# A change to a kernel

A Trainium2 kernel in Tile for eight cores. Each change is traced through the code before it is run; then its result is given, and at the end why.

## The inputs

From the reference program:

~~~python
kernel_name = 'mk_flamingo_gated_d2_seqx_r4_f70459'
~~~

The reference program's inputs, by name, type and shape, before any split over the cores:

~~~text
x: bfloat16 [4, 512, 256]
ctx_768: bfloat16 [4, 64, 192]
g_xattn: bfloat16 [2]
g_ffn: bfloat16 [2]
L0_xattn_Wq: bfloat16 [256, 256]
L0_xattn_bq: bfloat16 [256]
L0_xattn_Wk: bfloat16 [192, 256]
L0_xattn_bk: bfloat16 [256]
L0_xattn_Wv: bfloat16 [192, 256]
L0_xattn_bv: bfloat16 [256]
L0_xattn_Wo: bfloat16 [256, 256]
L0_xattn_bo: bfloat16 [256]
L0_ffn_Wg: bfloat16 [8, 256]
L0_ffn_bg: bfloat16 [8]
L0_ffn_w1: bfloat16 [8, 512, 256]
L0_ffn_w2: bfloat16 [8, 256, 256]
L1_xattn_w_q: bfloat16 [256, 1024]
L1_xattn_w_k: bfloat16 [192, 1024]
L1_xattn_w_v: bfloat16 [192, 1024]
L1_xattn_w_out: bfloat16 [1024, 256]
L1_xattn_b_out: bfloat16 [256]
L1_ffn_Win: bfloat16 [256, 64]
L1_ffn_bin_: bfloat16 [64]
L1_ffn_W1: bfloat16 [64, 16]
L1_ffn_b1: bfloat16 [64, 16]
L1_ffn_W2: bfloat16 [64, 16]
L1_ffn_b2: bfloat16 [64]
L1_ffn_Wout: bfloat16 [64, 256]
L1_ffn_bout: bfloat16 [256]
~~~

## The kernel

This version passes the check below.

~~~python
import concourse.bass as bass
import concourse.tile as tile
from concourse import mybir
from concourse.masks import make_identity
BF = mybir.dt.bfloat16
FH = mybir.dt.float16
F32 = mybir.dt.float32
AF = mybir.ActivationFunctionType
ALU = mybir.AluOpType
AX = mybir.AxisListType
CLAMP = 10000.0
EPS = 1e-5
REDO_ENGINES = (mybir.EngineType.PE, mybir.EngineType.DVE, mybir.EngineType.Activation, mybir.EngineType.Pool)
def input_shard_spec():
    return {
        "x": (("core_a", "core_b"), "hbm", None),
        "ctx_768": (("core_a", "core_b"), None, None),
    }
def kernel(tc: tile.TileContext, ins: dict, outs: list) -> None:
    nc = tc.nc
    out = outs[0]
    with (
        tc.sbuf_pool(name="cst", bufs=1) as cst,
        tc.sbuf_pool(name="wrk", bufs=3) as wrk,
        tc.psum_pool(name="ps", bufs=3) as psp,
        tc.psum_pool(name="pacc", bufs=1) as pacc,
    ):
        def ct(shape, dt=BF, name=None):
            return cst.tile(shape, dt, name=name + ("x" if ex[0] else ""))
        def wt(shape, dt=BF, name=None):
            return wrk.tile(shape, dt, name=f"{name}_{cur[0]}")
        cur = [0]
        ex = [False]
        def ps(dt=F32):
            return psp.tile([128, 512 if dt == F32 else 1024], dt, name="ps", tag=f"ps{cur[0]}")
        def pa():
            return pacc.tile([128, 512], F32, name="acc", tag=f"acc{cur[0]}")
        mm = nc.tensor.matmul
        row = lambda ap: ap.rearrange("(o n) -> o n", o=1)
        x_sb = ct([128, 2, 256], BF, "x_sb")
        nc.sync.dma_start(out=x_sb[:], in_=ins["x"].rearrange("b (t p) d -> p (b t) d", t=2))
        ctx_sb = ct([64, 192], BF, "ctx_sb")
        nc.scalar.dma_start(out=ctx_sb[:], in_=ins["ctx_768"].rearrange("b k c -> (b k) c"))
        wk0 = ct([96, 2, 256], BF, "wk0")
        nc.sync.dma_start(out=wk0[:], in_=ins["L0_xattn_Wk"].rearrange("(k p) n -> p k n", p=96))
        wq0 = ct([128, 2, 256], BF, "wq0")
        nc.sync.dma_start(out=wq0[:], in_=ins["L0_xattn_Wq"].rearrange("(k p) n -> p k n", p=128))
        bqk = ct([128, 2, 2], BF, "bqk")
        nc.scalar.dma_start(out=bqk[:, 1, :], in_=ins["L0_xattn_bk"].rearrange("(k p) -> p k", p=128))
        nc.scalar.dma_start(out=bqk[:, 0, :], in_=ins["L0_xattn_bq"].rearrange("(k p) -> p k", p=128))
        wv0 = ct([96, 2, 256], BF, "wv0")
        nc.sync.dma_start(out=wv0[:], in_=ins["L0_xattn_Wv"].rearrange("(k p) n -> p k n", p=96))
        rows = ct([1, 3, 256], BF, "rows")
        nc.scalar.dma_start(out=rows[:, 0, :], in_=row(ins["L0_xattn_bv"]))
        nc.scalar.dma_start(out=rows[:, 1, :], in_=row(ins["L0_xattn_bo"]))
        wo0 = ct([128, 2, 256], BF, "wo0")
        nc.sync.dma_start(out=wo0[:], in_=ins["L0_xattn_Wo"].rearrange("(k p) n -> p k n", p=128))
        g_sb = ct([128, 4], BF, "g_sb")
        wg = ct([128, 2, 8], BF, "wg")
        bgr = ct([1, 8], BF, "bgr")
        def loads_a():
            nc.gpsimd.dma_start(out=g_sb[:, 0:2], in_=row(ins["g_xattn"]).broadcast_to([128, 2]))
            nc.gpsimd.dma_start(out=g_sb[:, 2:4], in_=row(ins["g_ffn"]).broadcast_to([128, 2]))
            for k in range(2):
                nc.gpsimd.dma_start(out=wg[:, k, :], in_=ins["L0_ffn_Wg"][:, k * 128:(k + 1) * 128].rearrange("e p -> p e"))
            nc.gpsimd.dma_start(out=bgr[:], in_=row(ins["L0_ffn_bg"]))
        w1t = [ct([128, 2, 1024], BF, f"w1t{i}") for i in range(4)]
        w2t = [ct([128, 2, 512], BF, f"w2t{i}") for i in range(4)]
        w1f = ins["L0_ffn_w1"].rearrange("e f d -> (e f) d")
        w2f = ins["L0_ffn_w2"].rearrange("e d f -> (e d) f")
        for i in range(4):
            nc.sync.dma_start_transpose(out=w1t[i][:], in_=w1f[i * 1024:(i + 1) * 1024, :])
            nc.sync.dma_start_transpose(out=w2t[i][:], in_=w2f[i * 512:(i + 1) * 512, :])
        wq1t = ct([128, 8, 256], BF, "wq1t")
        nc.sync.dma_start_transpose(out=wq1t[:], in_=ins["L1_xattn_w_q"][:, :])
        wk1 = ct([96, 2, 1024], BF, "wk1")
        nc.sync.dma_start(out=wk1[:], in_=ins["L1_xattn_w_k"].rearrange("(k p) n -> p k n", p=96))
        wv1 = ct([96, 2, 1024], BF, "wv1")
        nc.sync.dma_start(out=wv1[:], in_=ins["L1_xattn_w_v"].rearrange("(k p) n -> p k n", p=96))
        wo1 = ct([128, 8, 256], BF, "wo1")
        nc.sync.dma_start(out=wo1[:], in_=ins["L1_xattn_w_out"].rearrange("(k p) n -> p k n", p=128))
        win = ct([128, 2, 64], BF, "win")
        nc.sync.dma_start(out=win[:], in_=ins["L1_ffn_Win"].rearrange("(k p) n -> p k n", p=128))
        w1s = ct([64, 16], BF, "w1s")
        e1 = ct([65, 64, 16], BF, "e1")
        nc.sync.dma_start(out=e1[64:65].rearrange("p m i -> p (m i)"), in_=ins["L1_ffn_b1"].rearrange("m i -> (m i)").rearrange("(o n) -> o n", o=1))
        wout = ct([65, 256], BF, "wout")
        nc.sync.dma_start(out=wout[0:64, :], in_=ins["L1_ffn_Wout"][:, :])
        nc.sync.dma_start(out=wout[64:65, :], in_=row(ins["L1_ffn_bout"]))
        cols64 = ct([64, 2], BF, "cols64")
        w2c = ct([128, 8], BF, "w2c")
        def loads_b():
            nc.gpsimd.dma_start(out=w2c[:], in_=ins["L1_ffn_W2"].rearrange("(c m) i -> (m i) c", c=8))
            nc.gpsimd.dma_start(out=w1s[:], in_=ins["L1_ffn_W1"][:, :])
            nc.gpsimd.dma_start(out=rows[:, 2, :], in_=row(ins["L1_xattn_b_out"]))
            nc.gpsimd.dma_start(out=cols64[:, 0:1], in_=ins["L1_ffn_bin_"].rearrange("(p o) -> p o", o=1))
            nc.gpsimd.dma_start(out=cols64[:, 1:2], in_=ins["L1_ffn_b2"].rearrange("(p o) -> p o", o=1))
        ones = ct([128, 128], BF, "ones")
        nc.vector.memset(ones[:], 1.0)
        eps = ct([128, 1], F32, "eps")
        nc.vector.memset(eps[:], EPS)
        ident = ct([128, 128], BF, "ident")
        make_identity(nc, ident[:])
        idh = ct([128, 128], FH, "idh")
        nc.vector.tensor_copy(idh[:], ident[:])
        m16 = ct([128, 8], BF, "m16")
        nc.gpsimd.affine_select(out=m16[:], in_=ones[:, :8], pattern=[[-16, 8]], compare_op=ALU.is_ge, fill=0.0, base=0, channel_multiplier=1)
        nc.gpsimd.affine_select(out=m16[:], in_=m16[:], pattern=[[16, 8]], compare_op=ALU.is_ge, fill=0.0, base=15, channel_multiplier=-1)
        iota8 = ct([128, 8], F32, "iota8")
        nc.gpsimd.iota(iota8[:], pattern=[[1, 8]], base=0, channel_multiplier=0, allow_small_or_imprecise_dtypes=True)
        mhalf = ct([128, 1], F32, "mhalf")
        nc.vector.memset(mhalf[:], -0.5)
        tg = ct([128, 4], F32, "tg")
        rs0 = ct([128, 2, 16, 1], F32, "rs0")
        rs1 = ct([128, 2, 16], BF, "rs1")
        tq = ct([128, 2], F32, "tq")
        blk = ct([128, 2], BF, "blk")
        nc.vector.memset(blk[:], 0.0)
        nc.vector.memset(blk[0:64, 0:1], 1.0)
        nc.vector.memset(blk[64:128, 1:2], 1.0)
        def gates():
            nc.scalar.activation(tg[:], g_sb[:], AF.Tanh)
            nc.vector.tensor_scalar(out=tq[:, 0:1], in0=tg[:, 2:3], scalar1=0.25, scalar2=None, op0=ALU.mult)
            nc.vector.tensor_scalar(out=tq[:, 1:2], in0=tg[:, 2:3], scalar1=-0.25, scalar2=None, op0=ALU.mult)
        def layernorm_T(xin, nm, dt):
            st = wt([128, 6], F32, "st")
            mv = wt([128, 2], F32, "mv")
            nc.vector.bn_stats(out=st[:], in_=xin)
            nc.vector.bn_aggr(out=mv[:], in_=st[:])
            rs = wt([128, 1], F32, "rs")
            nc.gpsimd.tensor_tensor(out=rs[:], in0=mv[:, 1:2], in1=eps[:], op=ALU.add)
            nc.gpsimd.tensor_tensor(out=rs[:], in0=rs[:], in1=mhalf[:], op=ALU.pow)
            y = wt([128, 256], dt, "y" + str(dt))
            yT = ct([128, 2, 128], dt, nm)
            nc.vector.tensor_scalar(out=y[:], in0=xin, scalar1=mv[:, 0:1], scalar2=rs[:], op0=ALU.subtract, op1=ALU.mult)
            p = ps(dt)
            for k in range(2):
                nc.tensor.transpose(p[:, k * 128:(k + 1) * 128], y[:, k * 128:(k + 1) * 128], (idh if dt == FH else ident)[:])
            nc.scalar.copy(yT[:].rearrange("p k t -> p (k t)"), p[:, :256])
            return yT
        ctxT = ct([96, 2, 2, 64], BF, "ctxT")
        p = ps(BF)
        for k in range(2):
            nc.tensor.transpose(p[:96, k * 64:(k + 1) * 64], ctx_sb[:, k * 96:(k + 1) * 96], ident[:64, :64])
        for r in range(2):
            nc.vector.tensor_copy(ctxT[:, :, r, :], p[:96, :128].rearrange("p (k n) -> p k n", k=2))
        k0T = ct([128, 2, 64], F32, "k0T")
        k0bd = ct([128, 2, 8, 64], FH, "k0bd")
        p = ps()
        for m in range(2):
            for k in range(2):
                mm(p[:, m * 64:(m + 1) * 64], lhsT=wk0[:, k, m * 128:(m + 1) * 128], rhs=ctxT[:, k, 0, :], start=k == 0, stop=k == 1)
        for m in range(2):
            nc.vector.tensor_scalar(out=k0T[:, m, :], in0=p[:, m * 64:(m + 1) * 64], scalar1=bqk[:, 1, m:m + 1], scalar2=0.25, op0=ALU.add, op1=ALU.mult)
            nc.vector.tensor_tensor(out=k0bd[:, m], in0=k0T[:, m, :].unsqueeze(1).broadcast_to([128, 8, 64]),
                                    in1=m16[:].unsqueeze(2).broadcast_to([128, 8, 64]), op=ALU.mult)
        v0x = ct([128, 8, 2, 17], FH, "v0x")
        nc.vector.memset(v0x[:], 0.0)
        p = ps()
        mm(p[:, :256], lhsT=ones[0:1, :128], rhs=rows[:, 0, :], start=True, stop=False)
        for k in range(2):
            mm(p[:, :256], lhsT=ctxT[:, k].rearrange("p a b -> p (a b)"), rhs=wv0[:, k, :], start=False, stop=k == 1)
        pv = p[:, :256].rearrange("p (i h d) -> p i h d", i=8, h=2)
        for hh in range(2):
            s = slice(hh * 64, hh * 64 + 64)
            nc.vector.tensor_copy(v0x[s, :, hh, 0:16], pv[s, :, hh, :])
            nc.vector.memset(v0x[s, :, hh, 16:17], 1.0)
        def softmax_rows(pscore, eT, clip):
            p3 = pscore[:].rearrange("p (h k) -> p h k", h=8)
            sc = wt([128, 8, 64], F32, "sc")
            if clip:
                nc.vector.tensor_scalar(out=sc[:], in0=p3, scalar1=CLAMP, scalar2=-CLAMP, op0=ALU.min, op1=ALU.max)
            else:
                nc.vector.tensor_copy(sc[:], p3)
            mx = wt([128, 8, 1], F32, "mx")
            nc.vector.tensor_reduce(out=mx[:], in_=sc[:], axis=AX.X, op=ALU.max)
            nc.vector.tensor_tensor(out=sc[:], in0=sc[:], in1=mx[:].broadcast_to([128, 8, 64]), op=ALU.subtract)
            nc.scalar.activation(sc[:], sc[:], AF.Exp)
            sm = wt([128, 8, 1], F32, "sm")
            nc.vector.tensor_reduce(out=sm[:], in_=sc[:], axis=AX.X, op=ALU.add)
            nc.vector.reciprocal(out=sm[:], in_=sm[:])
            pn = wt([128, 8, 64], BF, "pn")
            nc.vector.tensor_tensor(out=pn[:], in0=sc[:], in1=sm[:].broadcast_to([128, 8, 64]), op=ALU.mult)
            pt = ps(BF)
            for c in range(4):
                nc.tensor.transpose(pt[:, c * 128:(c + 1) * 128], pn[:, 2 * c:2 * c + 2, :].rearrange("p h k -> p (h k)"), ident[:])
            nc.vector.tensor_copy(eT, pt[:, :512])
        X1, X2, X3, ZT = {}, {}, {}, {}
        def l0(t):
            xin = x_sb[:, t, :]
            yT = layernorm_T(xin, f"y0T{t}", FH)
            qT = ct([128, 2, 128], FH, f"q0T{t}")
            p = ps()
            for m in range(2):
                for k in range(2):
                    mm(p[:, m * 128:(m + 1) * 128], lhsT=wq0[:, k, m * 128:(m + 1) * 128], rhs=yT[:, k, :], start=k == 0, stop=k == 1)
            for m in range(2):
                nc.scalar.activation(qT[:, m, :], p[:, m * 128:(m + 1) * 128], AF.Identity, bias=bqk[:, 0, m:m + 1])
            eT = ct([128, 8, 128], BF, f"e0T{t}")
            po = pa()
            for hf in range(2):
                p = ps()
                ej = eT[:, hf * 4:(hf + 1) * 4, :].rearrange("p c t -> p (c t)")
                if ex[0]:
                    mm(p[:], lhsT=qT[:, hf, :], rhs=k0bd[:, hf].rearrange("p h k -> p (h k)"), start=True, stop=True)
                    softmax_rows(p, ej, True)
                else:
                    for c in range(4):
                        mm(p[:, c * 128:(c + 1) * 128], lhsT=k0bd[:, hf, 2 * c:2 * c + 2, :].rearrange("p h k -> p (h k)"), rhs=qT[:, hf, :], start=True, stop=True)
                    nc.scalar.activation(ej, p[:], AF.Exp)
                for c in range(4):
                    i = hf * 4 + c
                    mm(po[:, i * 34:(i + 1) * 34], lhsT=eT[:, i, :], rhs=v0x[:, i].rearrange("p h d -> p (h d)"), start=True, stop=True)
            p17 = po[:, :272].rearrange("p (h d) -> p h d", d=17)
            rc = rs0[:, t]
            nc.vector.reciprocal(out=rc, in_=p17[:, :, 16:17])
            o = wt([128, 16, 16], FH, "o")
            nc.vector.tensor_tensor(out=o[:], in0=p17[:, :, 0:16], in1=rc.broadcast_to([128, 16, 16]), op=ALU.mult)
            pt = ps(FH)
            for k in range(2):
                nc.tensor.transpose(pt[:, k * 128:(k + 1) * 128], o[:, k * 8:(k + 1) * 8, :].rearrange("p h d -> p (h d)"), idh[:])
            oT = wt([128, 2, 128], FH, "oT")
            nc.scalar.copy(oT[:].rearrange("p k t -> p (k t)"), pt[:, :256])
            p = ps()
            mm(p[:, :256], lhsT=ones[0:1, :128], rhs=rows[:, 1, :], start=True, stop=False)
            for k in range(2):
                mm(p[:, :256], lhsT=oT[:, k, :], rhs=wo0[:, k, :], start=False, stop=k == 1)
            X1[t] = ct([128, 256], F32, f"x1{t}")
            nc.vector.scalar_tensor_tensor(out=X1[t][:], in0=p[:, :256], scalar=tg[:, 0:1], in1=xin, op0=ALU.mult, op1=ALU.add)
        CB = {}
        def router(t):
            zT = ZT[t] = layernorm_T(X1[t][:], f"zT{t}", FH)
            lg = ps()
            mm(lg[:, :8], lhsT=ones[0:1, :128], rhs=bgr[:], start=True, stop=False)
            for k in range(2):
                mm(lg[:, :8], lhsT=zT[:, k, :], rhs=wg[:, k, :], start=False, stop=k == 1)
            mx8 = wt([128, 8], F32, "mx8")
            nc.vector.max(out=mx8[:], in_=lg[:, :8])
            ix8 = wt([128, 8], mybir.dt.uint32, "ix8")
            nc.vector.max_index(out=ix8[:], in_max=mx8[:], in_values=lg[:, :8])
            fx = wt([128, 2], F32, "fx")
            nc.vector.tensor_copy(fx[:], ix8[:, 0:2])
            dl = wt([128, 1], F32, "dl")
            nc.vector.tensor_tensor(out=dl[:], in0=mx8[:, 0:1], in1=mx8[:, 1:2], op=ALU.subtract)
            th = wt([128, 1], F32, "thr")
            nc.scalar.activation(th[:], dl[:], AF.Tanh, scale=0.5)
            w01 = wt([128, 2], F32, "w01")
            nc.vector.tensor_scalar(out=w01[:, 0:1], in0=th[:], scalar1=tq[:, 0:1], scalar2=tq[:, 0:1], op0=ALU.mult, op1=ALU.add)
            nc.vector.tensor_scalar(out=w01[:, 1:2], in0=th[:], scalar1=tq[:, 1:2], scalar2=tq[:, 0:1], op0=ALU.mult, op1=ALU.add)
            c0 = wt([128, 2, 8], F32, "c0")
            for j in range(2):
                nc.vector.tensor_scalar(out=c0[:, j, :], in0=iota8[:], scalar1=fx[:, j:j + 1], scalar2=w01[:, j:j + 1], op0=ALU.is_equal, op1=ALU.mult)
            cmb = wt([128, 8], BF, "cmb")
            nc.vector.tensor_tensor(out=cmb[:], in0=c0[:, 0, :], in1=c0[:, 1, :], op=ALU.add)
            cb = CB[t] = ct([128, 8, 128], BF, f"cb{t}")
            for j in range(2):
                p = ps()
                for u in range(4):
                    e = 4 * j + u
                    mm(p[:, u * 128:(u + 1) * 128], lhsT=cmb[:, e:e + 1].broadcast_to([128, 128]), rhs=ident[:], start=True, stop=True)
                nc.scalar.copy(cb[:, 4 * j:4 * j + 4, :].rearrange("p u t -> p (u t)"), p[:])
        def moe(t):
            acc = pa()
            zT, cb = ZT[t], CB[t]
            for e in range(8):
                p = ps()
                for c in range(4):
                    for k in range(2):
                        col = (e % 2) * 512 + c * 128
                        mm(p[:, c * 128:(c + 1) * 128], lhsT=w1t[e // 2][:, k, col:col + 128], rhs=zT[:, k, :], start=k == 0, stop=k == 1)
                th = wt([128, 256], F32, "th")
                nc.scalar.activation(th[:], p[:, 0:256], AF.Tanh, scale=0.5)
                u = wt([128, 2, 128], BF, "u")
                nc.scalar.copy(u[:].rearrange("p c t -> p (c t)"), p[:, 256:512])
                nc.gpsimd.tensor_tensor(out=u[:], in0=u[:], in1=cb[:, e, :].unsqueeze(1).broadcast_to([128, 2, 128]), op=ALU.mult)
                s = wt([128, 256], BF, "s")
                nc.vector.scalar_tensor_tensor(out=s[:], in0=th[:], scalar=1.0, in1=p[:, 0:256], op0=ALU.add, op1=ALU.mult)
                a = wt([128, 256], BF, "a")
                nc.vector.tensor_tensor(out=a[:], in0=s[:], in1=u[:].rearrange("p c t -> p (c t)"), op=ALU.mult)
                for c in range(2):
                    mm(acc[:, :256], lhsT=a[:, c * 128:(c + 1) * 128], rhs=w2t[e // 2][:, c, (e % 2) * 256:(e % 2 + 1) * 256],
                       start=(e == 0 and c == 0), stop=(e == 7 and c == 1))
            X2[t] = ct([128, 256], F32, f"x2{t}")
            nc.vector.tensor_tensor(out=X2[t][:], in0=acc[:, :256], in1=X1[t][:], op=ALU.add)
        a1 = ct([128, 2, 1024], BF, "a1")
        vw1 = ct([128, 8, 256], BF, "vw1")
        w2bd = ct([128, 8, 64], BF, "w2bd")
        def pre1():
            k1bd = ct([128, 8, 2, 64], BF, "k1bd")
            v1bd = ct([128, 8, 2, 64], BF, "v1bd")
            for (bd, w, sc_) in ((k1bd, wk1, 0.125), (v1bd, wv1, 1.0)):
                nc.gpsimd.memset(bd[:], 0.0)
                p = ps()
                for i in range(8):
                    for k in range(2):
                        mm(p[:, i * 64:(i + 1) * 64], lhsT=w[:, k, i * 128:(i + 1) * 128], rhs=ctxT[:, k, 0, :], start=k == 0, stop=k == 1)
                p3 = p[:].rearrange("p (i n) -> p i n", i=8)
                for hh in range(2):
                    s = slice(hh * 64, hh * 64 + 64)
                    nc.scalar.activation(bd[s, :, hh, :], p3[s], AF.Copy, scale=sc_)
            for c in range(2):
                for h2 in range(2):
                    p = ps()
                    for i in range(4):
                        ii = h2 * 4 + i
                        mm(p[:, i * 128:(i + 1) * 128], lhsT=wq1t[:, ii, c * 128:(c + 1) * 128], rhs=k1bd[:, ii].rearrange("p h k -> p (h k)"), start=True, stop=True)
                    nc.vector.tensor_copy(a1[:, c, h2 * 512:(h2 + 1) * 512], p[:])
            for j in range(4):
                p = ps()
                for u in range(2):
                    i = 2 * j + u
                    mm(p[:, u * 256:(u + 1) * 256], lhsT=v1bd[:, i].rearrange("p h k -> p (h k)"), rhs=wo1[:, i, :], start=True, stop=True)
                nc.scalar.copy(vw1[:, 2 * j:2 * j + 2, :].rearrange("p u t -> p (u t)"), p[:])
            nc.gpsimd.affine_select(out=e1[:64], in_=w1s[:].unsqueeze(1).broadcast_to([64, 64, 16]), pattern=[[-1, 64], [0, 16]],
                                    compare_op=ALU.is_equal, fill=0.0, base=0, channel_multiplier=1)
            nc.gpsimd.affine_select(out=w2bd[:], in_=w2c[:].unsqueeze(2).broadcast_to([128, 8, 64]), pattern=[[128, 8], [-16, 64]],
                                    compare_op=ALU.is_ge, fill=0.0, base=0, channel_multiplier=1)
            nc.gpsimd.affine_select(out=w2bd[:], in_=w2bd[:], pattern=[[-128, 8], [16, 64]],
                                    compare_op=ALU.is_ge, fill=0.0, base=15, channel_multiplier=-1)
        def l1(t):
            yT = layernorm_T(X2[t][:], f"y1T{t}", BF)
            pT = ct([128, 8, 128], BF, f"p1T{t}")
            if ex[0]:
                for hf in range(2):
                    p = ps()
                    for k in range(2):
                        mm(p[:], lhsT=yT[:, k, :], rhs=a1[:, k, hf * 512:(hf + 1) * 512], start=k == 0, stop=k == 1)
                    softmax_rows(p, pT[:, hf * 4:(hf + 1) * 4, :].rearrange("p c t -> p (c t)"), False)
            else:
                eT = ct([128, 8, 128], BF, f"e1T{t}")
                psm = pa()
                for hf in range(2):
                    p = ps()
                    for c in range(4):
                        i = hf * 4 + c
                        for k in range(2):
                            mm(p[:, c * 128:(c + 1) * 128], lhsT=a1[:, k, i * 128:(i + 1) * 128], rhs=yT[:, k, :], start=k == 0, stop=k == 1)
                    nc.scalar.activation(eT[:, hf * 4:(hf + 1) * 4, :].rearrange("p c t -> p (c t)"), p[:], AF.Exp)
                    for c in range(4):
                        i = hf * 4 + c
                        mm(psm[:, 2 * i:2 * i + 2], lhsT=eT[:, i, :], rhs=blk[:], start=True, stop=True)
                with nc.allow_low_precision("softmax normaliser used as a matmul operand"):
                    nc.vector.reciprocal(out=rs1[:, t], in_=psm[:, :16])
                rcb = wt([128, 16, 64], BF, "rcb")
                nc.vector.tensor_copy(rcb[:], rs1[:, t].unsqueeze(2).broadcast_to([128, 16, 64]))
                for hf in range(2):
                    p = ps()
                    for c in range(4):
                        i = hf * 4 + c
                        mm(p[:, c * 128:(c + 1) * 128], lhsT=rcb[:, 2 * i:2 * i + 2, :].rearrange("p h k -> p (h k)"), rhs=ident[:], start=True, stop=True)
                    sl = slice(hf * 4, (hf + 1) * 4)
                    nc.vector.tensor_tensor(out=pT[:, sl, :].rearrange("p c t -> p (c t)"), in0=p[:], in1=eT[:, sl, :].rearrange("p c t -> p (c t)"), op=ALU.mult)
            acc = pa()
            mm(acc[:, :256], lhsT=ones[0:1, :128], rhs=rows[:, 2, :], start=True, stop=False)
            for i in range(8):
                mm(acc[:, :256], lhsT=pT[:, i, :], rhs=vw1[:, i, :], start=False, stop=i == 7)
            X3[t] = ct([128, 256], F32, f"x3{t}")
            nc.vector.scalar_tensor_tensor(out=X3[t][:], in0=acc[:, :256], scalar=tg[:, 1:2], in1=X2[t][:], op0=ALU.mult, op1=ALU.add)
        MINE = {t: ct([128, 256], BF, f"mine{t}") for t in range(2)}
        def ffn(t):
            wT = layernorm_T(X3[t][:], f"w3T{t}", BF)
            sT = wt([65, 128], BF, "sT")
            nc.gpsimd.memset(sT[64:65, :], 1.0)
            p = ps()
            for k in range(2):
                mm(p[:64, :128], lhsT=win[:, k, :], rhs=wT[:, k, :], start=k == 0, stop=k == 1)
            nc.scalar.activation(sT[:64, :], p[:64, :128], AF.Identity, bias=cols64[:, 0:1])
            hT = wt([128, 8, 128], BF, "hT")
            pg = pa()
            for j in range(2):
                p = ps()
                for u in range(4):
                    c = 4 * j + u
                    mm(p[:, u * 128:(u + 1) * 128], lhsT=e1[:, c * 8:(c + 1) * 8, :].rearrange("p m i -> p (m i)"), rhs=sT[:], start=True, stop=True)
                hj = hT[:, 4 * j:4 * j + 4, :].rearrange("p c t -> p (c t)")
                if j == 0:
                    nc.scalar.activation(hj, p[:], AF.Relu)
                else:
                    nc.vector.tensor_scalar(out=hj, in0=p[:], scalar1=0.0, scalar2=None, op0=ALU.max)
                for u in range(4):
                    c = 4 * j + u
                    mm(pg[:64, :128], lhsT=w2bd[:, c, :], rhs=hT[:, c, :], start=c == 0, stop=c == 7)
            gT = wt([65, 128], BF, "gT")
            nc.gpsimd.memset(gT[64:65, :], 1.0)
            nc.scalar.activation(gT[:64, :], pg[:64, :128], AF.Identity, bias=cols64[:, 1:2])
            p = ps()
            mm(p[:, :256], lhsT=gT[:], rhs=wout[:], start=True, stop=True)
            nc.vector.scalar_tensor_tensor(out=MINE[t][:], in0=p[:, :256], scalar=tg[:, 3:4], in1=X3[t][:], op0=ALU.mult, op1=ALU.add)
        def run(fn, t):
            cur[0] = t
            fn(t)
        loads_a()
        gates()
        run(l0, 0)
        run(l0, 1)
        run(router, 0)
        run(moe, 0)
        loads_b()
        run(router, 1)
        pre1()
        run(l1, 0)
        run(ffn, 0)
        run(moe, 1)
        run(l1, 1)
        run(ffn, 1)
        ck = ct([128, 64], F32, "ck")
        cb_ = ct([128, 64], BF, "ckb")
        for (v, o) in ((rs0[:].rearrange("p t h o -> p (t h o)"), 0), (rs1[:].rearrange("p t h -> p (t h)"), 32)):
            nc.gpsimd.tensor_scalar(out=ck[:, o:o + 32], in0=v, scalar1=1e15, scalar2=1e-30, op0=ALU.min, op1=ALU.max)
            nc.vector.tensor_tensor(out=cb_[:, o:o + 32], in0=ck[:, o:o + 32], in1=v, op=ALU.not_equal)
        p = ps()
        mm(p[0:1, :64], lhsT=ones[:, 0:1], rhs=cb_[:], start=True, stop=True)
        bad = ct([1, 1], mybir.dt.int32, "bad")
        LAST = nc.vector.tensor_reduce(out=bad[:], in_=p[0:1, :64], axis=AX.X, op=ALU.max)
        isbad = nc.values_load(bad[:], engines=REDO_ENGINES, min_val=0, max_val=128)
        with tc.If(isbad > 0, preferred_fallthrough_block=False, name="redo"):
            ex[0] = True
            for t in range(2):
                for fn in (l0, router, moe, l1, ffn):
                    run(fn, t)
            ex[0] = False
        every = [ct([128, 8, 256], BF, f"every{t}") for t in range(2)]
        of = out.rearrange("b s d -> (b s d)").rearrange("(r t p f) -> t p r f", r=8, t=2, p=128)
        tc.hold_ready_signals([list(range(8))], LAST.ins)
        with tc.collective(replica_groups=[list(range(8))], shared_outs=[every[0][:], every[1][:]], sems=2) as cc:
            sems = cc.sems
            for t in range(2):
                cc.remote_dma_broadcast_einops(every[t][:], MINE[t][:], remote_sem=sems[t], repeat="R p f -> S p R f")
            for t in range(2):
                cc.wait_inc(sems[t], 16, acquire=[every[t][:]])
        for t in range(2):
            nc.sync.dma_start(out=of[t], in_=every[t][:])
~~~

## The check

Each version is built for the chip and then run in the instruction-level simulator with its race detector on. The run must end, and the outputs must be finite and agree with the reference within bounds. A version can fail by a data race, a semaphore race, a deadlock, NaN or inf, wrong values, a read of memory that it has not written, or a refusal by the build. The simulator fills memory that was never written with NaN and refuses most reads of bytes that still belong to an earlier tile. Tile gives a tile its slot at its first write; tiles of one tag take their slots in the order in which the code first writes them, while other ready work may be reordered; a deadlock over slots is found when the kernel is built.

## Change 1, to the kernel above

~~~diff
--- before.py
+++ after.py
@@ -51,19 +51,16 @@
         wv0 = ct([96, 2, 256], BF, "wv0")
         nc.sync.dma_start(out=wv0[:], in_=ins["L0_xattn_Wv"].rearrange("(k p) n -> p k n", p=96))
         rows = ct([1, 3, 256], BF, "rows")
-        nc.scalar.dma_start(out=rows[:, 0, :], in_=row(ins["L0_xattn_bv"]))
-        nc.scalar.dma_start(out=rows[:, 1, :], in_=row(ins["L0_xattn_bo"]))
         wo0 = ct([128, 2, 256], BF, "wo0")
         nc.sync.dma_start(out=wo0[:], in_=ins["L0_xattn_Wo"].rearrange("(k p) n -> p k n", p=128))
         g_sb = ct([128, 4], BF, "g_sb")
         wg = ct([128, 2, 8], BF, "wg")
         bgr = ct([1, 8], BF, "bgr")
         def loads_a():
+            nc.gpsimd.dma_start(out=rows[:, 0, :], in_=row(ins["L0_xattn_bv"]))
+            nc.gpsimd.dma_start(out=rows[:, 1, :], in_=row(ins["L0_xattn_bo"]))
             nc.gpsimd.dma_start(out=g_sb[:, 0:2], in_=row(ins["g_xattn"]).broadcast_to([128, 2]))
             nc.gpsimd.dma_start(out=g_sb[:, 2:4], in_=row(ins["g_ffn"]).broadcast_to([128, 2]))
-            for k in range(2):
-                nc.gpsimd.dma_start(out=wg[:, k, :], in_=ins["L0_ffn_Wg"][:, k * 128:(k + 1) * 128].rearrange("e p -> p e"))
-            nc.gpsimd.dma_start(out=bgr[:], in_=row(ins["L0_ffn_bg"]))
         w1t = [ct([128, 2, 1024], BF, f"w1t{i}") for i in range(4)]
         w2t = [ct([128, 2, 512], BF, f"w2t{i}") for i in range(4)]
         w1f = ins["L0_ffn_w1"].rearrange("e f d -> (e f) d")
@@ -71,6 +68,10 @@
         for i in range(4):
             nc.sync.dma_start_transpose(out=w1t[i][:], in_=w1f[i * 1024:(i + 1) * 1024, :])
             nc.sync.dma_start_transpose(out=w2t[i][:], in_=w2f[i * 512:(i + 1) * 512, :])
+            if i == 0:
+                for k in range(2):
+                    nc.sync.dma_start(out=wg[:, k, :], in_=ins["L0_ffn_Wg"][:, k * 128:(k + 1) * 128].rearrange("e p -> p e"))
+                nc.sync.dma_start(out=bgr[:], in_=row(ins["L0_ffn_bg"]))
         wq1t = ct([128, 8, 256], BF, "wq1t")
         nc.sync.dma_start_transpose(out=wq1t[:], in_=ins["L1_xattn_w_q"][:, :])
         wk1 = ct([96, 2, 1024], BF, "wk1")
@@ -97,23 +98,23 @@
             nc.gpsimd.dma_start(out=cols64[:, 1:2], in_=ins["L1_ffn_b2"].rearrange("(p o) -> p o", o=1))
         ones = ct([128, 128], BF, "ones")
         nc.vector.memset(ones[:], 1.0)
-        eps = ct([128, 1], F32, "eps")
-        nc.vector.memset(eps[:], EPS)
+        mhalf = ct([128, 1], F32, "mhalf")
+        nc.vector.memset(mhalf[:], -0.5)
+        warm = ct([1, 1], F32, "warm")
+        nc.scalar.activation(warm[:], ones[0:1, 0:1], AF.Tanh)
         ident = ct([128, 128], BF, "ident")
         make_identity(nc, ident[:])
         idh = ct([128, 128], FH, "idh")
         nc.vector.tensor_copy(idh[:], ident[:])
-        m16 = ct([128, 8], BF, "m16")
+        m16 = ct([128, 8], FH, "m16")
         nc.gpsimd.affine_select(out=m16[:], in_=ones[:, :8], pattern=[[-16, 8]], compare_op=ALU.is_ge, fill=0.0, base=0, channel_multiplier=1)
         nc.gpsimd.affine_select(out=m16[:], in_=m16[:], pattern=[[16, 8]], compare_op=ALU.is_ge, fill=0.0, base=15, channel_multiplier=-1)
-        iota8 = ct([128, 8], F32, "iota8")
-        nc.gpsimd.iota(iota8[:], pattern=[[1, 8]], base=0, channel_multiplier=0, allow_small_or_imprecise_dtypes=True)
-        mhalf = ct([128, 1], F32, "mhalf")
-        nc.vector.memset(mhalf[:], -0.5)
+        iota8 = ct([128, 2, 8], F32, "iota8")
+        nc.gpsimd.iota(iota8[:], pattern=[[0, 2], [1, 8]], base=0, channel_multiplier=0, allow_small_or_imprecise_dtypes=True)
         tg = ct([128, 4], F32, "tg")
         rs0 = ct([128, 2, 16, 1], F32, "rs0")
         rs1 = ct([128, 2, 16], BF, "rs1")
-        tq = ct([128, 2], F32, "tq")
+        tq = ct([128, 1], F32, "tq")
         blk = ct([128, 2], BF, "blk")
         nc.vector.memset(blk[:], 0.0)
         nc.vector.memset(blk[0:64, 0:1], 1.0)
@@ -121,14 +122,13 @@
         def gates():
             nc.scalar.activation(tg[:], g_sb[:], AF.Tanh)
             nc.vector.tensor_scalar(out=tq[:, 0:1], in0=tg[:, 2:3], scalar1=0.25, scalar2=None, op0=ALU.mult)
-            nc.vector.tensor_scalar(out=tq[:, 1:2], in0=tg[:, 2:3], scalar1=-0.25, scalar2=None, op0=ALU.mult)
         def layernorm_T(xin, nm, dt):
             st = wt([128, 6], F32, "st")
             mv = wt([128, 2], F32, "mv")
             nc.vector.bn_stats(out=st[:], in_=xin)
             nc.vector.bn_aggr(out=mv[:], in_=st[:])
             rs = wt([128, 1], F32, "rs")
-            nc.gpsimd.tensor_tensor(out=rs[:], in0=mv[:, 1:2], in1=eps[:], op=ALU.add)
+            nc.vector.tensor_scalar(out=rs[:], in0=mv[:, 1:2], scalar1=EPS, scalar2=None, op0=ALU.add)
             nc.gpsimd.tensor_tensor(out=rs[:], in0=rs[:], in1=mhalf[:], op=ALU.pow)
             y = wt([128, 256], dt, "y" + str(dt))
             yT = ct([128, 2, 128], dt, nm)
@@ -144,7 +144,7 @@
             nc.tensor.transpose(p[:96, k * 64:(k + 1) * 64], ctx_sb[:, k * 96:(k + 1) * 96], ident[:64, :64])
         for r in range(2):
             nc.vector.tensor_copy(ctxT[:, :, r, :], p[:96, :128].rearrange("p (k n) -> p k n", k=2))
-        k0T = ct([128, 2, 64], F32, "k0T")
+        k0T = ct([128, 2, 64], FH, "k0T")
         k0bd = ct([128, 2, 8, 64], FH, "k0bd")
         p = ps()
         for m in range(2):
@@ -238,36 +238,43 @@
             nc.vector.max(out=mx8[:], in_=lg[:, :8])
             ix8 = wt([128, 8], mybir.dt.uint32, "ix8")
             nc.vector.max_index(out=ix8[:], in_max=mx8[:], in_values=lg[:, :8])
-            fx = wt([128, 2], F32, "fx")
-            nc.vector.tensor_copy(fx[:], ix8[:, 0:2])
             dl = wt([128, 1], F32, "dl")
             nc.vector.tensor_tensor(out=dl[:], in0=mx8[:, 0:1], in1=mx8[:, 1:2], op=ALU.subtract)
             th = wt([128, 1], F32, "thr")
             nc.scalar.activation(th[:], dl[:], AF.Tanh, scale=0.5)
-            w01 = wt([128, 2], F32, "w01")
-            nc.vector.tensor_scalar(out=w01[:, 0:1], in0=th[:], scalar1=tq[:, 0:1], scalar2=tq[:, 0:1], op0=ALU.mult, op1=ALU.add)
-            nc.vector.tensor_scalar(out=w01[:, 1:2], in0=th[:], scalar1=tq[:, 1:2], scalar2=tq[:, 0:1], op0=ALU.mult, op1=ALU.add)
-            c0 = wt([128, 2, 8], F32, "c0")
-            for j in range(2):
-                nc.vector.tensor_scalar(out=c0[:, j, :], in0=iota8[:], scalar1=fx[:, j:j + 1], scalar2=w01[:, j:j + 1], op0=ALU.is_equal, op1=ALU.mult)
-            cmb = wt([128, 8], BF, "cmb")
-            nc.vector.tensor_tensor(out=cmb[:], in0=c0[:, 0, :], in1=c0[:, 1, :], op=ALU.add)
+            fx = wt([128, 2], F32, "fx")
+            nc.vector.tensor_copy(fx[:], ix8[:, 0:2])
+            oh = wt([128, 2, 8], F32, "oh")
+            nc.vector.tensor_tensor(out=oh[:], in0=iota8[:], in1=fx[:].unsqueeze(2).broadcast_to([128, 2, 8]), op=ALU.is_equal)
+            us = wt([128, 2, 8], F32, "us")
+            nc.vector.tensor_tensor(out=us[:, 0, :], in0=oh[:, 0, :], in1=oh[:, 1, :], op=ALU.subtract)
+            nc.vector.tensor_tensor(out=us[:, 1, :], in0=oh[:, 0, :], in1=oh[:, 1, :], op=ALU.add)
+            cmb = CMB[t] = ct([128, 8], BF, f"cmb{t}")
+            nc.vector.scalar_tensor_tensor(out=cmb[:], in0=us[:, 0, :], scalar=th[:], in1=us[:, 1, :], op0=ALU.mult, op1=ALU.add)
+        CMB = {}
+        def combine(t):
             cb = CB[t] = ct([128, 8, 128], BF, f"cb{t}")
             for j in range(2):
                 p = ps()
                 for u in range(4):
                     e = 4 * j + u
-                    mm(p[:, u * 128:(u + 1) * 128], lhsT=cmb[:, e:e + 1].broadcast_to([128, 128]), rhs=ident[:], start=True, stop=True)
+                    mm(p[:, u * 128:(u + 1) * 128], lhsT=CMB[t][:, e:e + 1].broadcast_to([128, 128]), rhs=ident[:], start=True, stop=True)
                 nc.scalar.copy(cb[:, 4 * j:4 * j + 4, :].rearrange("p u t -> p (u t)"), p[:])
         def moe(t):
             acc = pa()
-            zT, cb = ZT[t], CB[t]
-            for e in range(8):
+            zT = ZT[t]
+            def up(e):
                 p = ps()
                 for c in range(4):
                     for k in range(2):
                         col = (e % 2) * 512 + c * 128
                         mm(p[:, c * 128:(c + 1) * 128], lhsT=w1t[e // 2][:, k, col:col + 128], rhs=zT[:, k, :], start=k == 0, stop=k == 1)
+                return p
+            ahead = {0: up(0)}
+            combine(t)
+            cb = CB[t]
+            for e in range(8):
+                p = ahead.pop(e) if e in ahead else up(e)
                 th = wt([128, 256], F32, "th")
                 nc.scalar.activation(th[:], p[:, 0:256], AF.Tanh, scale=0.5)
                 u = wt([128, 2, 128], BF, "u")
@@ -281,7 +288,7 @@
                     mm(acc[:, :256], lhsT=a[:, c * 128:(c + 1) * 128], rhs=w2t[e // 2][:, c, (e % 2) * 256:(e % 2 + 1) * 256],
                        start=(e == 0 and c == 0), stop=(e == 7 and c == 1))
             X2[t] = ct([128, 256], F32, f"x2{t}")
-            nc.vector.tensor_tensor(out=X2[t][:], in0=acc[:, :256], in1=X1[t][:], op=ALU.add)
+            nc.vector.scalar_tensor_tensor(out=X2[t][:], in0=acc[:, :256], scalar=tq[:], in1=X1[t][:], op0=ALU.mult, op1=ALU.add)
         a1 = ct([128, 2, 1024], BF, "a1")
         vw1 = ct([128, 8, 256], BF, "vw1")
         w2bd = ct([128, 8, 64], BF, "w2bd")
@@ -329,27 +336,31 @@
             else:
                 eT = ct([128, 8, 128], BF, f"e1T{t}")
                 psm = pa()
-                for hf in range(2):
+                def scores(hf):
                     p = ps()
+                    sl = slice(hf * 4, (hf + 1) * 4)
                     for c in range(4):
                         i = hf * 4 + c
                         for k in range(2):
                             mm(p[:, c * 128:(c + 1) * 128], lhsT=a1[:, k, i * 128:(i + 1) * 128], rhs=yT[:, k, :], start=k == 0, stop=k == 1)
-                    nc.scalar.activation(eT[:, hf * 4:(hf + 1) * 4, :].rearrange("p c t -> p (c t)"), p[:], AF.Exp)
-                    for c in range(4):
-                        i = hf * 4 + c
+                    nc.scalar.activation(eT[:, sl, :].rearrange("p c t -> p (c t)"), p[:], AF.Exp)
+                def normalise(hf):
+                    sl = slice(hf * 4, (hf + 1) * 4)
+                    hs = slice(hf * 8, hf * 8 + 8)
+                    for i in range(hf * 4, hf * 4 + 4):
                         mm(psm[:, 2 * i:2 * i + 2], lhsT=eT[:, i, :], rhs=blk[:], start=True, stop=True)
-                with nc.allow_low_precision("softmax normaliser used as a matmul operand"):
-                    nc.vector.reciprocal(out=rs1[:, t], in_=psm[:, :16])
-                rcb = wt([128, 16, 64], BF, "rcb")
-                nc.vector.tensor_copy(rcb[:], rs1[:, t].unsqueeze(2).broadcast_to([128, 16, 64]))
-                for hf in range(2):
+                    with nc.allow_low_precision("softmax normaliser used as a matmul operand"):
+                        nc.vector.reciprocal(out=rs1[:, t, hs], in_=psm[:, hs])
+                    rcb = wt([128, 8, 64], BF, "rcb")
+                    nc.vector.tensor_copy(rcb[:], rs1[:, t, hs].unsqueeze(2).broadcast_to([128, 8, 64]))
                     p = ps()
                     for c in range(4):
-                        i = hf * 4 + c
-                        mm(p[:, c * 128:(c + 1) * 128], lhsT=rcb[:, 2 * i:2 * i + 2, :].rearrange("p h k -> p (h k)"), rhs=ident[:], start=True, stop=True)
-                    sl = slice(hf * 4, (hf + 1) * 4)
+                        mm(p[:, c * 128:(c + 1) * 128], lhsT=rcb[:, 2 * c:2 * c + 2, :].rearrange("p h k -> p (h k)"), rhs=ident[:], start=True, stop=True)
                     nc.vector.tensor_tensor(out=pT[:, sl, :].rearrange("p c t -> p (c t)"), in0=p[:], in1=eT[:, sl, :].rearrange("p c t -> p (c t)"), op=ALU.mult)
+                scores(0)
+                scores(1)
+                normalise(0)
+                normalise(1)
             acc = pa()
             mm(acc[:, :256], lhsT=ones[0:1, :128], rhs=rows[:, 2, :], start=True, stop=False)
             for i in range(8):
@@ -397,16 +408,16 @@
         run(moe, 0)
         loads_b()
         run(router, 1)
+        run(moe, 1)
         pre1()
         run(l1, 0)
+        run(l1, 1)
         run(ffn, 0)
-        run(moe, 1)
-        run(l1, 1)
         run(ffn, 1)
         ck = ct([128, 64], F32, "ck")
         cb_ = ct([128, 64], BF, "ckb")
         for (v, o) in ((rs0[:].rearrange("p t h o -> p (t h o)"), 0), (rs1[:].rearrange("p t h -> p (t h)"), 32)):
-            nc.gpsimd.tensor_scalar(out=ck[:, o:o + 32], in0=v, scalar1=1e15, scalar2=1e-30, op0=ALU.min, op1=ALU.max)
+            nc.vector.tensor_scalar(out=ck[:, o:o + 32], in0=v, scalar1=1e15, scalar2=1e-30, op0=ALU.min, op1=ALU.max)
             nc.vector.tensor_tensor(out=cb_[:, o:o + 32], in0=ck[:, o:o + 32], in1=v, op=ALU.not_equal)
         p = ps()
         mm(p[0:1, :64], lhsT=ones[:, 0:1], rhs=cb_[:], start=True, stop=True)
~~~

### Trace

1. The diff, in order.
 - `rows[:, 0, :]` and `rows[:, 1, :]`: loads leave body-level `nc.scalar` and enter `loads_a()` on `nc.gpsimd`.
 - `wg`, `bgr`: leave `loads_a()` for `nc.sync`, after the i == 0 transposes.
 - `eps` goes; `mhalf` moves up; `warm` [1,1] is added; `m16` becomes FH; `iota8` becomes [128,2,8]; `tq` becomes [128,1].
 - `layernorm_T`: the eps add goes to VectorE as an immediate.
 - `k0T` becomes FH.
 - `router`: one-hot algebra into `CMB[t]`; the broadcast moves to `combine(t)`.
 - `moe`: `up(0)` runs ahead of `combine`; `tq` is applied at `X2`.
 - `l1`: split into `scores` and `normalise`, with `rcb` [128,8,64].
 - Run order: `moe,1` before `pre1`, `l1,1` before `ffn,0`. The `ck` clamp goes to VectorE.

2. The `rows` move. `rows = ct([1, 3, 256], BF, "rows")` has no memset. Its writers after the change are `loads_a()` (indices 0 and 1) and `loads_b()` (index 2). A `def` emits nothing; the call does. Where is the call? It stands unchanged near the end: `loads_a()`, `gates()`, `run(l0, 0)`. The last hunk, `-397 +408`, begins after that point. Its offset of 11 is the 7 carried into the `-329 +336` hunk plus that hunk's growth of 4, so no unseen edit moved the call.

3. Readers of `rows`. Index 1 is read in `l0`, by `mm(p[:, :256], lhsT=ones[0:1, :128], rhs=rows[:, 1, :], ...)`, first at `run(l0, 0)`, after the call, so that one closes. Index 2 is read in `l1`, after `loads_b()`, also closed. Index 0 is read by the `v0x` block: `mm(p[:, :256], lhsT=ones[0:1, :128], rhs=rows[:, 0, :], start=True, stop=False)`. Is that block inside a function? It is not. It sits at body level between `v0x = ct(...)` and `def softmax_rows`, so it is emitted while the body is walked, well before `loads_a()`.

4. Consequence of that order. Dependencies are recorded from the access history as instructions are traced. At the `v0x` matmul the history of `rows` is empty: no producer exists, so no wait on a load is made. The later gpsimd DMA into `rows[:, 0, :]` is a write after that read and is ordered behind it. Reordering of ready work cannot swap the pair, since the recorded edge runs from read to write. In the passing code `nc.scalar.dma_start(out=rows[:, 0, :], ...)` stood above the block and supplied the bytes. Now the matmul reads 256 bf16 values that nobody has written. The tile's first write is traced only in `loads_a()`. This is a certain fault, independent of schedule.

5. `wg` and `bgr`. Both writes are traced in the `i == 0` branch at body level; readers are in `router`, called later. The plain DMAs share the SP queue with transposes, and the Trainium skill says a transpose next to ordinary DMAs needs nothing. `wg[:, k, :]` is 128 × 8 short runs, far under 65,535 per engine. Closed.

6. Constants. `warm` reads `ones[0:1, 0:1]`, memset just above. `mhalf` is written before `layernorm_T` runs. No `eps` tile reader remains, since the add is now `scalar1=EPS`. `iota8` pattern `[[0, 2], [1, 8]]` fills 16 values as 0..7 twice. `m16` is read with `k0T`, both FH; 0 and 1 are exact in that format. Closed.

7. Router algebra. Previously weight 0 was tq·(1+th) and weight 1 was tq·(1−th), with tq = 0.25·tanh. Now `us[:, 0]` = oh0−oh1 and `us[:, 1]` = oh0+oh1, so `cmb` = (oh0−oh1)·th + oh0+oh1: 1+th at the first index, 1−th at the second, 0 elsewhere. The missing factor returns in `X2` through `scalar=tq[:]`, a [128,1] F32 operand with one PSUM tensor input. The values agree. `CMB = {}` runs before any call of `router`.

8. Slots in `moe`. Tag `ps{t}` has 3 slots: `up(0)` takes one and `combine` takes two. Does `up(1)` deadlock? It needs a slot of that tag to come free, such as that of `up(0)`, whose readers (the Tanh, the `u` copy, the `s` product) depend on `cb`, `th` and `u`. `cb` comes from the two `combine` tiles, already written and drained by `nc.scalar.copy`. There is no cycle.

9. Slots in `l1`. Two score tiles and one `normalise` tile fit the 3 slots; each score tile is freed by its Exp. `psm` keeps the single `acc{t}` slot until the second reciprocal, and the later `acc = pa()` is first written after `pT`. In `normalise(1)`, `psm` columns 8–15 are single start/stop matmuls with nothing accumulating across them, so cleared bits cost nothing. `rcb` index 2c..2c+1 stays within 8. Closed.

10. Run order and clamp. `moe,1` needs `router,1`, which precedes it; `l1` for both needs `a1` and `vw1` from `pre1`, which precedes both; `ffn` follows its own `l1`. The `ck` clamp on VectorE has SBUF operands and immediate scalars. Closed.

11. Weighing. Steps 5 to 10 turn up no other fault. Step 4 is certain and early: the `v0x` bias matmul reads `rows[:, 0, :]` before any write of it is traced. It is met before any NaN could travel on to `po`. It is not a race either, because the pair is ordered, only the wrong way round. The forecast is a read of unwritten memory; a smaller possibility is that it is reported as a build refusal or slot deadlock.

Verdict before the run: it reads memory that it has not written, or goes out of bounds (chance of passing: 3 in 100).

### Result

The version read memory that it had not written, or went out of bounds.

~~~text
concourse.bass_interp.WorkerFailure: Worker process crashed during simulation: 1 (exit code 1), 2 (exit code 1), 3 (exit code 1), 4 (exit code 1), 5 (exit code 1), 6 (exit code 1), 7 (exit code 1), 8 (exit code 1)
Worker 1 raised RuntimeError: Attempt to read data for sbuf tensor rows_119 (id: 12) accessed memory that's uninitialized
(The other workers' errors are in this exception's `raised`, and on stderr.)
~~~

## Trying a fix

Step 4 found this fault. The message's `rows_119` is `rows`; the uninitialized bytes are index 0, read by the body-level `v0x` bias matmul before `loads_a()` is called. The repair issues that load on `nc.gpsimd` directly after `rows` is declared; index 1 keeps its place.

~~~diff
--- before.py
+++ after.py
@@ -52,4 +52,5 @@
         nc.sync.dma_start(out=wv0[:], in_=ins["L0_xattn_Wv"].rearrange("(k p) n -> p k n", p=96))
         rows = ct([1, 3, 256], BF, "rows")
+        nc.gpsimd.dma_start(out=rows[:, 0, :], in_=row(ins["L0_xattn_bv"]))
         wo0 = ct([128, 2, 256], BF, "wo0")
         nc.sync.dma_start(out=wo0[:], in_=ins["L0_xattn_Wo"].rearrange("(k p) n -> p k n", p=128))
@@ -58,5 +59,4 @@
         bgr = ct([1, 8], BF, "bgr")
         def loads_a():
-            nc.gpsimd.dma_start(out=rows[:, 0, :], in_=row(ins["L0_xattn_bv"]))
             nc.gpsimd.dma_start(out=rows[:, 1, :], in_=row(ins["L0_xattn_bo"]))
             nc.gpsimd.dma_start(out=g_sb[:, 0:2], in_=row(ins["g_xattn"]).broadcast_to([128, 2]))
~~~

The load of `rows[:, 0, :]` is now traced before the `v0x` matmul, so the matmul waits for it, and index 1 is still written before `run(l0, 0)`. No tile, slot or byte is added. The remaining risk is a second fault that the early stop hid, in the router algebra, the `scores` and `normalise` split or the new run order; their slots and values trace cleanly, so a pass is likely. Chance of passing: 90 in 100.

The patched version passed the check.

The run confirms that the load of `rows[:, 0, :]`, traced above its reader, ends the fault, and that the early stop hid no second fault that the check can find; the patched version was not run on a chip. The patch cures it: the matmul gains a producer to wait for. The move to `nc.gpsimd` stays; only the grouping of this one load inside `loads_a()` is given up. Restoring the `nc.scalar` load at body level would also do, but would undo that line.

## Why change 1 failed

The rule is from the code and the Tile tracing order: a read depends only on writes already traced, and a load traced later can only be ordered after the read. In the passing kernel the body-level `nc.scalar` loads stood above the `v0x` block.

A chip would give wrong values: the matmul waits for no load, so the bias row would be whatever SBUF held, and `v0x` would carry it into layer 0's attention output.

The trace in hindsight. The forecast before the first run was right. Steps 2 to 4 decided it, and the line arithmetic of step 2 holds.

Step 8 is false where it says that the readers of `up(0)` "depend on `cb`, `th` and `u`": only the `u` multiply reads `cb[:, e, :]`, and it does not read the `up(0)` tile. The Tanh and the `u` copy read `p` alone, and the `s` product reads `p` and `th`. The absence of a cycle still follows.

The result settles step 11's doubt: the build gave a program, and the simulator refused the read. The patched version keeps the slot, router and run-order changes and passes, so it supports the conclusions of steps 5 to 10 as well.

To carry over. When a load is moved from body level into a helper function, find the helper's call and check that it is traced before every reader of those bytes, at body level or in another helper's call, slice by slice.
